# A change to a kernel

A Trainium2 kernel in raw Bass. Each change is traced through the code before it is run; then its result is given, and at the end why.

## The inputs

From the reference program:

~~~python
kernel_name = 'mk_gnn_ffn_d1_gnn_r16_0cce89'
~~~

The reference program's inputs, by name, type and shape:

~~~text
x: float32 [3125, 256]
src: int32 [103125]
dst: int32 [103125]
edge_weight1: float32 [103125, 1]
L0_gnn_mW1: float32 [513, 256]
L0_gnn_mb1: float32 [256]
L0_gnn_ln_g: float32 [256]
L0_gnn_ln_b: float32 [256]
L0_gnn_mW2: float32 [256, 256]
L0_gnn_mb2: float32 [256]
L0_gnn_uW1: float32 [512, 256]
L0_gnn_ub1: float32 [256]
L0_gnn_uW2: float32 [256, 256]
L0_gnn_ub2: float32 [256]
L0_ffn_attention_mask: float32 [8, 1, 1, 256]
L0_ffn_wr: float32 [256, 1]
L0_ffn_br: float32 [1]
L0_ffn_w1: float32 [256, 1024]
L0_ffn_b1: float32 [1024]
L0_ffn_w2: float32 [1024, 256]
L0_ffn_b2: float32 [256]
~~~

## The kernel

This version passes the check below. Parts that the changes do not touch are left out, as marked.

~~~python
from contextlib import ExitStack
import concourse.bass as bass
from concourse import mybir
# ... lines 4 to 9 stand in the diff
P = 128
NODES, D = 3125, 256
EDGES = 103125
NB = 125
BLOCKS = NODES // NB
EP = 125
EC = EDGES // EP
CHUNKS = 5
CC = EC // CHUNKS
GROUP = 6
RI = -(-CC // GROUP)
CP = RI * GROUP
GI = 31
TC = GI * GROUP
TILES = CHUNKS * TC
PAIRS = TILES // 2
GROUPS = CHUNKS * GI
PG = GROUP // 2
NPART = 2
RB = GROUP
AHEAD = 2
DRAIN = 5
H = 1024
HC = H // P
TOPK = int(0.5 * NODES) - 1
LN_EPS = 1e-5
MAGIC = 12582912.0
assert NODES == NB * BLOCKS and EDGES == EP * EC and EC == CHUNKS * CC
assert TC >= (EP * CC + BLOCKS * (P - 1)) // P and TC % 2 == 0
def build(nc, io):
    x, src, dst, ew = io["x"], io["src"], io["dst"], io["edge_weight1"]
    mW1, mb1, ln_g, ln_b = io["L0_gnn_mW1"], io["L0_gnn_mb1"], io["L0_gnn_ln_g"], io["L0_gnn_ln_b"]
    mW2, mb2 = io["L0_gnn_mW2"], io["L0_gnn_mb2"]
    uW1, ub1, uW2, ub2 = io["L0_gnn_uW1"], io["L0_gnn_ub1"], io["L0_gnn_uW2"], io["L0_gnn_ub2"]
    wr, br, w1, b1 = io["L0_ffn_wr"], io["L0_ffn_br"], io["L0_ffn_w1"], io["L0_ffn_b1"]
# ... lines 45 to 51 stand in the diff
    out_v = out.rearrange("(b p) d -> p b d", p=NB)
    with ExitStack() as whole:
        def alloc(stack, name, shape, dt):
            return stack.enter_context(nc.sbuf_tensor(name, shape, dt))
        def semaphore(stack, name):
            return stack.enter_context(nc.semaphore(name))
        h_sb = alloc(whole, "h_sb", [NB, BLOCKS, D], F32)
        identf = alloc(whole, "identf", [P, P], F32)
        exph = alloc(whole, "exph", [P, BLOCKS], F32)
# ... lines 61 to 67 stand in the diff
        identb = alloc(edge_mem, "identb", [P, P], BF16)
        iota_n = alloc(edge_mem, "iota_n", [P, P], BF16)
        iota_q = alloc(edge_mem, "iota_q", [P, TC], BF16)
        iota_f = alloc(edge_mem, "iota_f", [P, P], F32)
        q_all = alloc(edge_mem, "q_all", [P, CHUNKS * CP + AHEAD], F32)
        r_all = alloc(edge_mem, "r_all", [P, CHUNKS * CP + AHEAD], F32)
        vals_all = alloc(edge_mem, "vals_all", [P, NPART, CHUNKS * CP + AHEAD], F32)
        q_col = q_all[:, 0:CHUNKS * CP].rearrange("p (c t) -> p c t", c=CHUNKS)
        r_col = r_all[:, 0:CHUNKS * CP].rearrange("p (c t) -> p c t", c=CHUNKS)
        vals = vals_all[:, :, 0:CHUNKS * CP].rearrange("p n (c t) -> p n c t", c=CHUNKS)
        tile_block = alloc(edge_mem, "tile_block", [1, TILES], I32)
        with ExitStack() as ctx:
            def sb(name, shape, dt):
                return alloc(ctx, name, shape, dt)
            def sem(name):
                return semaphore(ctx, name)
            src_i = sb("src_i", [EP, EC], I32)
            dst_i = sb("dst_i", [EP, EC], I32)
            ew_f = sb("ew_f", [EP, EC], F32)
            f1 = sb("f1", [EP, EC], F32)
            f2 = sb("f2", [EP, EC], F32)
            blk = sb("blk", [EP, EC], BF16)
            eq = sb("eq", [EP, BLOCKS, CC], BF16)
            cum = sb("cum", [EP, BLOCKS, CC], F32)
            pos = sb("pos", [EP, CC], F32)
            zero = sb("zero", [P, 1], F32)
            cnt = sb("cnt", [EP, BLOCKS], BF16)
            sm = sb("sm", [P, 12, BLOCKS], F32)
            tb_f = sb("tb_f", [P, 2], F32)
            tb_i = sb("tb_i", [P, 2 * CHUNKS], I32)
            tid = sb("tid", [P, 2], F32)
            tri = sb("tri", [P, P], BF16)
            onesb = sb("onesb", [P, P], BF16)
            stats = sb("stats", [NB, BLOCKS, 6], F32)
            mv = sb("mv", [NB, BLOCKS, 2], F32)
            rstd = sb("rstd", [NB, BLOCKS], F32)
# ... lines 104 to 122 stand in the diff
            s_mv1 = sem("s_mv1")
            s_rstd1 = sem("s_rstd1")
            s_h = sem("s_h")
            s_hx = sem("s_hx")
            s_hT = sem("s_hT")
            s_ab = sem("s_ab")
            s_abf = sem("s_abf")
            s_bst = [sem("s_bst0"), sem("s_bst1")]
            s_bo = sem("s_bo")
            s_w2g = sem("s_w2g")
            s_c = sem("s_c")
            s_row = sem("s_row")
            s_mv_rows = sem("s_mv_rows")
            s_rows_in = sem("s_rows_in")
            s_cnt = sem("s_cnt")
            s_cntm = sem("s_cntm")
            s_cntu = sem("s_cntu")
            s_tb = sem("s_tb")
            s_tbd = sem("s_tbd")
            s_tbl = sem("s_tbl")
            block = ctx.enter_context(nc.Block())
            @block.sync
            def _(sp):
                sp.dma_start(src_i[:, :], src.rearrange("(p t) -> p t", p=EP)).then_inc(s_edges, 16)
                sp.dma_start(h_sb[:, :, :], x_v).then_inc(s_x, 16)
                sp.dma_start(wij[:, :, 0:D], mW1[0:D, :].rearrange("(k p) n -> p k n", p=P)).then_inc(s_weights, 16)
                sp.dma_start(wij[:, :, D:2 * D], mW1[D:2 * D, :].rearrange("(k p) n -> p k n", p=P)).then_inc(s_weights, 16)
                sp.dma_start(mb1_b[:, :], mb1.rearrange("(a n) -> a n", a=1).broadcast_to([P, D])).then_inc(s_weights, 16)
# ... lines 151 to 157 stand in the diff
                    sp.dma_start(b_table[b * NB:(b + 1) * NB, :], b_out[:, b % 2, :]).then_inc(s_bst[b % 2], 16)
                sp.wait_ge(s_bst[0], 16 * 13)
                sp.wait_ge(s_bst[1], 16 * 12)
            @block.scalar
# ... lines 162 to 180 stand in the diff
                    act.dma_start(tile_block_d[c, 0:P].rearrange("(p a) -> p a", a=1),
                                  tb_i[:, 2 * c:2 * c + 1]).then_inc(s_tbd, 16)
                    act.dma_start(tile_block_d[c, P:TC].rearrange("(p a) -> p a", a=1),
                                  tb_i[0:TC - P, 2 * c + 1:2 * c + 2]).then_inc(s_tbd, 16)
# ... lines 185 to 191 stand in the diff
                pool.memset(identf[:, :], 0.0).then_inc(s_pool, 1)
                pool.wait_ge(s_pool, 2)
                pool.affine_select(out=identf[:, :], in_=identf[:, :], compare_op=ALU.not_equal, fill=1.0, base=0,
                                   pattern=[[-1, P]], channel_multiplier=1).then_inc(s_pool, 1)
                pool.iota(iota_f[:, :], pattern=[[1, P]], base=0, channel_multiplier=0,
                          allow_small_or_imprecise_dtypes=True).then_inc(s_pool, 1)
                pool.iota(iota_n[:, :], pattern=[[1, P]], base=0, channel_multiplier=0,
                          allow_small_or_imprecise_dtypes=True).then_inc(s_pool, 1)
                pool.iota(iota_q[:, :], pattern=[[1, TC]], base=0, channel_multiplier=0,
                          allow_small_or_imprecise_dtypes=True).then_inc(s_pool, 1)
                pool.iota(tid[:, :], pattern=[[P, 2]], base=0, channel_multiplier=1,
                          allow_small_or_imprecise_dtypes=True).then_inc(s_pool, 1)
                pool.memset(onesb[:, :], 1.0).then_inc(s_pool, 1)
                pool.wait_ge(s_pool, 8)
                pool.affine_select(out=tri[:, :], in_=onesb[:, :], compare_op=ALU.is_gt, fill=0.0, base=0,
                                   pattern=[[1, P]], channel_multiplier=-1).then_inc(s_pool, 1)
# ... lines 208 to 216 stand in the diff
                pool.memset(vals_all[:, :, :], 0.0).then_inc(s_pool, 1)
# ... lines 218 to 224 stand in the diff
                        if b >= 2:
                            pe.wait_ge(s_hT, b - 1)
                        for k in range(2):
                            mm = pe.transpose(psX[:, b % 2, k * P:k * P + NB], h_sb[:, b, k * P:(k + 1) * P],
                                              identf[0:NB, 0:NB])
                        mm.then_inc(s_hx, 1)
                    if b >= 1:
                        a = b - 1
# ... lines 233 to 238 stand in the diff
                        mm.then_inc(s_ab, 1)
                for k in range(2):
                    mm = pe.matmul(psC[0:1, 0:D], bcol[:, k:k + 1], w2raw[:, k, :], start=(k == 0), stop=(k == 1))
                mm.then_inc(s_c, 1)
                pe.wait_ge(s_pool, 9)
                for c in range(CHUNKS):
                    pe.wait_ge(s_cnt, c + 1)
                    if c:
                        pe.wait_ge(s_cntu, c)
                    pe.matmul(psK[0:EP, 0:BLOCKS], tri[0:EP, 0:EP], cnt[:, :], start=True, stop=True)
                    pe.matmul(psK[:, 64:64 + BLOCKS], onesb[0:EP, :], cnt[:, :], start=True, stop=True).then_inc(s_cntm, 1)
            @block.vector
            def _(dve):
                links = [0]
                def link(ins):
                    links[0] += 1
                    ins.then_inc(s_dve, 1)
                    dve.wait_ge(s_dve, links[0])
                V = nc.vector
                dve.wait_ge(s_x, 16)
                for b in range(BLOCKS):
                    ins = V.bn_stats(stats[:, b, :], h_sb[:, b, :])
                link(ins)
# ... lines 262 to 275 stand in the diff
                for b in range(BLOCKS):
                    V.tensor_scalar(h_sb[:, b, :], h_sb[:, b, :], mv[:, b, 0:1], rstd[:, b:b + 1],
# ... lines 278 to 306 stand in the diff
                link(V.tensor_scalar(f2[:, :], f2[:, :], -MAGIC, None, ALU.add))
                link(V.tensor_copy(blk[:, :], f2[:, :]))
                link(V.scalar_tensor_tensor(out=f1[:, :], in0=f2[:, :], scalar=-float(NB), in1=f1[:, :],
                                            op0=ALU.mult, op1=ALU.add))
                link(V.tensor_copy(f2[:, :], dst_i[:, :]))
                link(V.tensor_scalar(f2[:, :], f2[:, :], float(P), 1.0, ALU.mult, ALU.add))
                link(V.tensor_tensor(vals[0:EP, 0, :, 0:CC], chunked(f2[:, :]), chunked(f1[:, :]), ALU.add))
                put(1, ew_f[:, :])
                for c in range(CHUNKS):
                    cols = slice(c * CC, (c + 1) * CC)
                    for b in range(BLOCKS):
                        ins = V.tensor_scalar(eq[:, b, :], blk[:, cols], float(b), None, ALU.is_equal)
                    link(ins)
                    flat = eq[:, :, :].rearrange("p b t -> p (b t)")
                    link(V.tensor_tensor_scan(cum[:, :, :].rearrange("p b t -> p (b t)"), flat, flat, 0.0,
                                              ALU.add, ALU.bypass))
                    link(V.memset(sm[0:EP, 0, 0:1], 0.0))
                    link(V.tensor_copy(sm[0:EP, 0, 1:BLOCKS], cum[:, 0:BLOCKS - 1, CC - 1]))
                    link(V.tensor_tensor(sm[0:EP, 1, :], cum[:, :, CC - 1], sm[0:EP, 0, :], ALU.subtract))
                    ins = V.tensor_copy(cnt[:, :], sm[0:EP, 1, :])
                    ins.then_inc(s_cnt, 1)
                    dve.wait_ge(s_cntm, c + 1)
                    link(V.tensor_scalar(sm[:, 2, :], psK[:, 64:64 + BLOCKS], 1.0 / P, (P - 1.0) / P - 0.498,
                                         ALU.mult, ALU.add))
                    link(V.tensor_scalar(sm[:, 2, :], sm[:, 2, :], MAGIC, None, ALU.add))
                    link(V.tensor_scalar(sm[:, 2, :], sm[:, 2, :], -MAGIC, None, ALU.add))
                    link(V.tensor_tensor_scan(sm[:, 3, :], sm[:, 2, :], sm[:, 2, :], 0.0, ALU.add, ALU.bypass))
                    link(V.tensor_tensor(sm[:, 4, :], sm[:, 3, :], sm[:, 2, :], ALU.subtract))
                    link(V.scalar_tensor_tensor(out=sm[0:EP, 5, :], in0=sm[0:EP, 4, :], scalar=float(P),
                                                in1=psK[0:EP, 0:BLOCKS], op0=ALU.mult, op1=ALU.add))
                    ins = V.scalar_tensor_tensor(out=sm[0:EP, 6, :], in0=sm[0:EP, 5, :], scalar=-1.0,
                                                 in1=sm[0:EP, 0, :], op0=ALU.add, op1=ALU.subtract)
                    ins.then_inc(s_cntu, 1)
                    dve.wait_ge(s_cntu, c + 1)
                    for b in range(BLOCKS):
                        ins = V.scalar_tensor_tensor(out=cum[:, b, :], in0=cum[:, b, :], scalar=sm[0:EP, 6, b:b + 1],
                                                     in1=eq[:, b, :], op0=ALU.add, op1=ALU.mult)
                    link(ins)
                    link(V.tensor_reduce(pos[:, :], cum[:, :, :].rearrange("p b t -> p t b"), AX_X, ALU.add))
                    q = q_col[0:EP, c, 0:CC]
                    link(V.tensor_scalar(q, pos[:, :], 1.0 / P, -0.498, ALU.mult, ALU.add))
                    link(V.tensor_scalar(q, q, MAGIC, None, ALU.add))
                    link(V.tensor_scalar(q, q, -MAGIC, None, ALU.add))
                    link(V.scalar_tensor_tensor(out=r_col[0:EP, c, 0:CC], in0=q, scalar=-float(P), in1=pos[:, :],
                                                op0=ALU.mult, op1=ALU.add))
                    for n in range(2):
                        link(V.tensor_scalar(sm[:, 7, :], sm[:, 3, :], tid[:, n:n + 1], None, ALU.is_le))
                        link(V.tensor_reduce(tb_f[:, n:n + 1], sm[:, 7, :], AX_X, ALU.add))
                    V.tensor_scalar(tb_i[:, 2 * c:2 * c + 2], tb_f[:, :], BLOCKS - 1.0, None, ALU.min).then_inc(s_tb, 1)
                    dve.wait_ge(s_tb, c + 1)
        with ExitStack() as ctx:
            def sb(name, shape, dt):
                return alloc(ctx, name, shape, dt)
            def sem(name):
                return semaphore(ctx, name)
            loc = sb("loc", [P, TILES], F32)
            idx = sb("idx", [P, TILES], I32)
            idx_pair = sb("idx_pair", [P, PG, 2], I32)
            ewp = sb("ewp", [P, TILES, 3], BF16)
            or_ = sb("or_", [P, RB, P], F32)
            oq = sb("oq", [P, RB, NPART, TC], F32)
            zerob = sb("zerob", [P, P], BF16)
# ... lines 369 to 375 stand in the diff
            act1 = sb("act1", [P, PG, 2, D], F32)
            normed = sb("normed", [P, PG, 2, D], F32)
            nT = sb("nT", [P, PG, 2, 2, P], F32)
            msg = sb("msg", [P, PG, 2, D], F32)
            stat6 = sb("stat6", [P, PG, 2, 6], F32)
            meanvar = sb("meanvar", [P, PG, 2, 2], F32)
            vare = sb("vare", [P, PG, 2], F32)
            neg_mean = sb("neg_mean", [P, PG, 2], F32)
            rstd_e = sb("rstd_e", [P, PG, 2], F32)
            shift = sb("shift", [P, PG, 2], F32)
            psR = ctx.enter_context(nc.psum_tensor("psR", [P, 512], F32))
            psT = ctx.enter_context(nc.psum_tensor("psT", [P, 1024], BF16))
            psH = ctx.enter_context(nc.psum_tensor("psH", [P, 2, D], F32))
            psM = ctx.enter_context(nc.psum_tensor("psM", [P, 2, 2, P], F32))
            ps2 = ctx.enter_context(nc.psum_tensor("ps2", [P, 2, D], F32))
            psG = ctx.enter_context(nc.psum_tensor("psG", [P, 2, D], F32))
            s_clear = sem("s_clear")
            s_rready = sem("s_rready")
            s_rused = sem("s_rused")
            s_rdone = sem("s_rdone")
            s_fin = sem("s_fin")
            s_sorted = sem("s_sorted")
            s_oh = sem("s_oh")
            s_turned = sem("s_turned")
            s_ohT = sem("s_ohT")
            s_gather = [[sem(f"s_gather{j}{n}") for n in range(2)] for j in range(PG)]
            s_idx = sem("s_idx")
            s_first = sem("s_first")
            s_hid = sem("s_hid")
            s_act1 = sem("s_act1")
            s_bn = sem("s_bn")
            s_mv = sem("s_mv")
            s_eps = sem("s_eps")
            s_pow = sem("s_pow")
            s_rstd = sem("s_rstd")
# ... lines 411 to 418 left out
            block = ctx.enter_context(nc.Block())
# ... lines 420 to 427 left out
            def run_slots(eng, prepare, slot, route, route_begin, route_end):
# ... lines 429 to 435 left out
                def group(g, routed=None):
                    prepare(g)
                    for jp in range(PG):
                        slot(g * PG + jp, g, jp, None if routed is None else routed)
# ... lines 440 to 451 left out
                for jp in range(PG):
                    slot(PAIRS + jp, GROUPS, jp, None)
                prepare(GROUPS + 1)
                for jp in range(DRAIN - PG):
                    slot(PAIRS + PG + jp, GROUPS + 1, jp, None)
# ... lines 457 to 459 left out
            def _(pool):
# ... lines 461 to 464 left out
                def slot(s, g, jp, routed):
                    if has(s, 0):
                        need(pool, s_hid, s - 2)
                        pool.tensor_copy(idx_pair[:, jp, :], idx[:, bass.ds(g * GROUP + 2 * jp, 2)]).then_inc(s_idx, 1)
                        need_apart(pool, (s_idx, s + 1))
                        for n in range(2):
                            pool.indirect_dma_start(
                                g_rows[:, jp, n, :], None, b_table[:, :],
                                bass.IndirectOffsetOnAxis(ap=idx_pair[:, jp, n:n + 1], axis=0)).then_inc(s_gather[jp][n], 16)
                    if has(s, 2):
                        k = (jp - 2) % PG
# ... lines 476 to 485 left out
            def _(act):
                def slot(s, g, jp, routed):
                    k2 = (jp - 2) % PG
# ... lines 489 to 492 left out
                    if has(s, 3):
                        act.wait_ge(s_rstd, s - 2)
                        need(act, s_nx, s - 5)
                        for n in range(2):
                            ins = nc.scalar.activation(normed[:, jp, n, :], act1[:, jp, n, :], ACT.Identity,
                                                       scale=rstd_e[:, jp, n:n + 1], bias=shift[:, jp, n:n + 1])
                        ins.then_inc(s_norm, 1)
                    if has(s, 1):
                        k = (jp - 1) % PG
                        act.wait_ge(s_turned, s)
                        need(act, s_first, s - 3)
                        nc.scalar.activation(ohT[:, k, :, :], psT[:, 0:2 * P].rearrange("p (n e) -> p n e", n=2),
                                             ACT.Copy).then_inc(s_ohT, 1)
                    if has(s, 2):
                        act.wait_ge(s_oh, s - 1)
                        need(act, s_sum, s - 4)
                        nc.scalar.activation(ohf[:, k2, :, :], ohb[:, k2, :, 0:NB], ACT.Copy).then_inc(s_ohf, 1)
                    if has(s, 4):
                        k = (jp - 1) % PG
# ... lines 512 to 514 left out
                    if has(s, 3):
                        act.wait_ge(s_nx, s - 2)
                        need(act, s_second, s - 5)
                        nc.scalar.activation(nT[:, jp, :, :, :], psM[:, :, :, :], ACT.Copy).then_inc(s_nT, 1)
                run_slots(act, lambda g: None, slot, lambda rc, j: None, lambda c: None, lambda c: None)
            @block.tensor
            def _(pe):
                regs = [pe.alloc_register(f"pe_block{n}") for n in range(GROUP)]
                iota_zero = iota_q[:, :].unsqueeze(1).broadcast_to([P, NPART, TC])
                def route_begin(c):
                    if isinstance(c, int):
                        pe.wait_ge(s_clear, 1)
                    else:
                        pe.wait_ge(s_sorted, c)
                    pe.matmul(psR[:, 0:NPART * TC], zerob[0:EP, :], iota_zero[0:EP, :, :], start=True, stop=False)
                def route_end(c):
                    pe.matmul(psR[:, 0:NPART * TC], zerob[0:EP, :], iota_zero[0:EP, :, :], start=False,
                              stop=True).then_inc(s_rdone, 1)
                def route(rc, j):
                    pe.wait_ge(s_rready, rc + 1)
                    pe.matmul(psR[:, 0:NPART * TC], or_[0:EP, j % RB, :], oq[0:EP, j % RB, :, :],
                              start=False, stop=False).then_inc(s_rused, 1)
                def prepare(g):
                    lo = g * GROUP - 4
                    n0 = 0
                    if isinstance(lo, int) and lo < 0:
                        n0, lo = -lo, 0
                    n1 = GROUP
                    if isinstance(g, int) and g * GROUP - 4 + n1 > TILES:
                        n1 = TILES - (g * GROUP - 4)
                    if n1 > n0:
                        pe.reg_load(regs[n0:n1], tile_block[0:1, bass.ds(lo, n1 - n0)])
                def slot(s, g, jp, routed):
                    if has(s, 2):
                        k = (jp - 2) % PG
                        pe.wait_ge(s_ohT, s - 1)
# ... lines 551 to 560 stand in the diff
                        pe.wait_ge(s_oh, s)
                        need(pe, s_ohT, s - 1)
                        for n in range(2):
                            mm = pe.transpose(psT[:, n * P:(n + 1) * P], ohb[:, k, n, :], identb[:, :])
                        mm.then_inc(s_turned, 1)
                    if has(s, 5):
                        k = (jp - 2) % PG
                        pe.wait_ge(s_msg, s - 4)
                        pe.wait_ge(s_ohf, s - 4)
                        need(pe, s_agg, 2 * s - 10)
                        for n in range(2):
                            mm = pe.matmul(psG[0:NB, n, :], ohf[:, k, n, :], msg[:, k, n, :], start=True, stop=True)
                        mm.then_inc(s_sum, 1)
                    if has(s, 4):
                        k = (jp - 1) % PG
                        pe.wait_ge(s_nT, s - 3)
                        need(pe, s_msg, s - 4)
                        for n in range(2):
                            pe.matmul(ps2[:, n, :], ones3[:, :], c_rows[:, :], start=True, stop=False)
                            for q in range(2):
                                mm = pe.matmul(ps2[:, n, :], nT[:, k, n, q, :], w2g[:, q, :],
                                               start=False, stop=(q == 1))
                        mm.then_inc(s_second, 1)
                    if has(s, 3):
                        pe.wait_ge(s_norm, s - 2)
                        need(pe, s_nT, s - 3)
                        for n in range(2):
                            for q in range(2):
                                mm = pe.transpose(psM[:, n, q, :], normed[:, jp, n, q * P:(q + 1) * P], identf[:, :])
                        mm.then_inc(s_nx, 1)
                    if routed is not None:
                        route(routed + 2 * jp, 2 * jp)
                        route(routed + 2 * jp + 1, 2 * jp + 1)
                run_slots(pe, prepare, slot, route, route_begin, route_end)
            @block.vector
            def _(dve):
# ... lines 597 to 599 left out
                def one_hot_r(rc, j):
                    need(dve, s_rused, rc - RB + 1)
                    V.tensor_scalar(or_[0:EP, j % RB, :], iota_n[0:EP, :], r_all[0:EP, bass.ds(rc, 1)], None,
                                    ALU.is_equal)
                def one_hot_q(rc, j):
                    c_t = bass.ds(rc, 1)
                    for n in range(NPART):
                        ins = V.tensor_scalar(oq[0:EP, j % RB, n, :], iota_q[0:EP, :], q_all[0:EP, c_t],
                                              vals_all[0:EP, n, c_t], ALU.is_equal, ALU.mult)
                    ins.then_inc(s_rready, 1)
# ... lines 610 to 617 left out
                def route_end(c):
                    dve.wait_ge(s_rdone, c + 1)
                    cols = bass.ds(c * TC, TC)
                    if not isinstance(c, int):
                        dve.wait_ge(s_fin, c * 8)
                    def link(n, ins):
                        ins.then_inc(s_fin, 1)
                        dve.wait_ge(s_fin, c * 8 + n)
# ... lines 626 to 629 left out
                    link(5, V.tensor_tensor(ew_r[:, 0, :], psR[:, TC:2 * TC], ewp[:, cols, 0], ALU.subtract))
                    link(6, V.tensor_copy(ewp[:, cols, 1], ew_r[:, 0, :]))
                    link(7, V.tensor_tensor(ew_r[:, 1, :], ew_r[:, 0, :], ewp[:, cols, 1], ALU.subtract))
# ... lines 633 to 635 left out
                def prepare(g):
# ... lines 637 to 640 left out
                    if n0 < GROUP:
# ... lines 642 to 644 left out
                        dve.reg_load(regs[n0:n1], tile_block[0:1, bass.ds(lo, n1 - n0)])
                def slot(s, g, jp, routed):
                    if has(s, 2):
                        k = (jp - 2) % PG
# ... lines 649 to 653 left out
                        V.tensor_tensor(hid[:, k, :, :], psH[:, :, :], g_rows[:, k, :, :], ALU.add).then_inc(s_hid, 1)
# ... lines 655 to 663 left out
                    if has(s, 2):
                        need_apart(dve, (s_bn, 2 * s - 2), (s_rstd, s - 4))
                        for n in range(2):
                            ins = V.bn_aggr(meanvar[:, k, n, :], stat6[:, k, n, :])
                        ins.then_inc(s_mv, 1)
                    def add(n):
# ... lines 670 to 673 left out
                        room = agg[:, bass.ds(b, 1), :].rearrange("p a n -> p (a n)")
# ... lines 675 to 679 left out
                    if has(s, 0):
                        need_apart(dve, (s_turned, s - 2), (s_ohf, s - 2))
                        for n in range(2):
                            t = g * GROUP + 2 * jp + n
                            V.tensor_scalar(ohb[:, jp, n, 0:NB], iota_n[:, 0:NB], loc[:, bass.ds(t, 1)], None,
                                            ALU.is_equal)
                        V.tensor_copy(ohb[:, jp, :, NB:P], ewp[:, bass.ds(g * GROUP + 2 * jp, 2), :]).then_inc(s_oh, 1)
# ... lines 687 to 689 left out
        edge_mem.close()
        x_sb = alloc(whole, "x_sb", [NB, BLOCKS, D], F32)
        wts = (alloc(whole, "uw1", [P, 4, D], F32), alloc(whole, "uw2", [P, 2, D], F32),
               alloc(whole, "ub1c", [P, 2], F32), alloc(whole, "ub2b", [P, D], F32), alloc(whole, "wrb", [P, D], F32),
               alloc(whole, "brb", [P, 1], F32), alloc(whole, "w1s", [P, 2, H], F32), alloc(whole, "b1c", [P, HC], F32),
               alloc(whole, "w2s", [P, HC, D], F32), alloc(whole, "b2r", [1, D], F32))
        with nc.Block() as block:
            @block.sync
            def _(sp):
                def bc(v):
                    return v.rearrange("(a n) -> a n", a=1)
                todo = [(x_sb[:, :, :], x_v), (wts[0][:, :, :], uW1.rearrange("(k p) n -> p k n", p=P)),
                        (wts[1][:, :, :], uW2.rearrange("(k p) n -> p k n", p=P)),
                        (wts[2][:, :], ub1.rearrange("(k p) -> p k", p=P)),
                        (wts[3][:, :], bc(ub2).broadcast_to([P, D])),
                        (wts[4][:, :], wr.rearrange("n a -> a n").broadcast_to([P, D])),
                        (wts[5][:, :], bc(br).broadcast_to([P, 1])),
# ... lines 707 to 710 left out
                for to, frm in todo:
                    sp.dma_start(to, frm, allow_slow_non_contiguous=True).then_inc(s_late, 16)
                sp.wait_ge(s_late, 16 * len(todo))
        node_phase(nc, io, out_v, x_sb, h_sb, agg, identf, exph, score_d, wts)
def node_phase(nc, io, out_v, x_sb, h_sb, agg, identf, exph, score_d, wts):
    with ExitStack() as ctx:
        def sb(name, shape, dt):
            return ctx.enter_context(nc.sbuf_tensor(name, shape, dt))
        def sem(name):
            return ctx.enter_context(nc.semaphore(name))
        def bank(name):
            return ctx.enter_context(nc.psum_tensor(name, [P, 512], F32))
# ... lines 723 to 726 left out
        CUT = (0, 320, GN)
# ... lines 728 to 768 left out
        s_row = sem("s_row_n")
# ... lines 770 to 781 left out
        block = ctx.enter_context(nc.Block())
# ... lines 783 to 794 left out
        def at(ap, b, n=1):
            v = ap[:, bass.ds(b, n), :] if len(ap.shape) == 3 else ap[:, bass.ds(b, n)]
            return v.rearrange("p a n -> p (a n)") if len(ap.shape) == 3 else v
        @block.sync
        def _(sp):
            sp.wait_ge(s_score, NG)
            sp.dma_start(score_d.rearrange("b p -> p b"), score[:, :], allow_slow_non_contiguous=True).then_inc(s_scd, 16)
            sp.wait_ge(s_scd, 16)
            sp.dma_start(row[:, :], score_d.rearrange("(a b) p -> a (b p)", a=1).broadcast_to([NB, NODES])).then_inc(s_row, 16)
            for g in range(NG):
                sp.wait_ge(s_fin, g + 1)
                sp.dma_start(out_v[:, g * GB:(g + 1) * GB, :], x_sb[:, g * GB:(g + 1) * GB, :]).then_inc(s_out, 16)
            sp.wait_ge(s_out, 16 * NG)
        @block.gpsimd
        def _(pool):
# ... lines 810 to 815 left out
            pool.tensor_tensor(x_sb[:, :, :], x_sb[:, :, :], ub2b[0:NB, :].unsqueeze(1).broadcast_to([NB, BLOCKS, D]),
# ... lines 817 to 846 left out
        def _(act):
            def body(g):
                for k in range(GB):
# ... lines 850 to 853 left out
                    nc.scalar.activation(fT[:, :, k * NB:(k + 1) * NB],
                                         psX[k % 2][:, :].rearrange("p (q n) -> p q n", q=4)[:, :, 0:NB],
                                         ACT.Copy).then_inc(s_fT, 1)
# ... lines 857 to 865 left out
            def out_rows(g):
                for k in range(GB):
                    b = g * GB + k - GB
                    act.wait_ge(s_z, b + 1)
                    nc.scalar.activation(at(agg, b), psY[k % 2][0:NB, 0:D], ACT.Copy).then_inc(s_Y, 1)
            def body2(g):
                for k in range(GB):
# ... lines 873 to 876 left out
                    nc.scalar.activation(x2T[:, :, k * NB:(k + 1) * NB],
                                         psX[k % 2][:, 0:2 * P].rearrange("p (q n) -> p q n", q=2)[:, :, 0:NB],
                                         ACT.Copy).then_inc(s_x2T, 1)
# ... lines 880 to 891 left out
        def _(pe):
            pe.wait_ge(s_con, 4)
            def turn(g):
                for k in range(GB):
# ... lines 896 to 898 left out
                    for q in range(4):
                        mm = pe.transpose(psX[k % 2][:, q * P:q * P + NB], stage[:, k, q, :], identf[0:NB, 0:NB])
                    mm.then_inc(s_fx, 1)
            def first(g):
                pe.wait_ge(s_fT, g * GB + GB)
                for f in range(2):
                    for n in range(2):
                        o = 2 * f + n
                        need(pe, s_u1, g * 4 + o - 1)
                        for q in range(4):
                            mm = pe.matmul(psU[o % 2][:, 0:CUT[n + 1] - CUT[n]], uw1[:, q, f * P:(f + 1) * P],
                                           fT[:, q, CUT[n]:CUT[n + 1]], start=(q == 0), stop=(q == 3))
                        mm.then_inc(s_u, 1)
            def second(g):
                pe.wait_ge(s_u1, g * 4)
                for k in range(GB):
                    b = g * GB + k - GB
                    need(pe, s_x1, before(b, k) + 1)
                    for q in range(2):
                        mm = pe.matmul(psY[k % 2][0:NB, 0:D], u1[:, q, k * NB:(k + 1) * NB], uw2[:, q, :],
                                       start=(q == 0), stop=(q == 1))
                    mm.then_inc(s_y, 1)
# ... lines 921 to 927 left out
            def turn2(g):
                for k in range(GB):
# ... lines 930 to 932 left out
                    for q in range(2):
                        mm = pe.transpose(psX[k % 2][:, q * P:q * P + NB], stage2[:, k, q, :], identf[0:NB, 0:NB])
                    mm.then_inc(s_gx, 1)
            def first2(g):
                pe.wait_ge(s_x2T, g * GB + GB)
                for hc in range(HC):
                    for n in range(2):
                        o = 2 * hc + n
                        need(pe, s_g, g * 2 * HC + o - 1)
                        for q in range(2):
                            mm = pe.matmul(psU[o % 2][:, 0:CUT[n + 1] - CUT[n]], w1s[:, q, hc * P:(hc + 1) * P],
                                           x2T[:, q, CUT[n]:CUT[n + 1]], start=(q == 0), stop=(q == 1))
                        mm.then_inc(s_f, 1)
            def second2(g):
                pe.wait_ge(s_g, g * 2 * HC)
                for k in range(GB):
# ... lines 949 to 951 left out
                    for hc in range(HC):
                        mm = pe.matmul(psY[k % 2][0:NB, 0:D], gT[:, hc, k * NB:(k + 1) * NB], w2s[:, hc, :],
                                       start=False, stop=(hc == HC - 1))
                    mm.then_inc(s_z, 1)
# ... lines 956 to 962 left out
        def _(dve):
# ... lines 964 to 970 left out
            def finish(g):
# ... lines 972 to 979 left out
                for k in range(GB):
                    b = g * GB + k - GB
                    ins = V.bn_stats(stat[:, k, :], at(x_sb, b))
                ins.then_inc(s_st, 1)
                dve.wait_ge(s_st, g)
                dve.sem_inc(s_apart, 1)
                for k in range(GB):
                    ins = V.bn_aggr(mv[:, k, :], stat[:, k, :])
                ins.then_inc(s_mvn, 1)
# ... lines 989 to 991 left out
                for k in range(GB):
                    b = g * GB + k - GB
                    ins = V.tensor_scalar(x2s[:, k, :], at(x_sb, b), mv[:, k, 0:1], rs[:, k:k + 1],
                                          ALU.subtract, ALU.mult)
                ins.then_inc(s_x2, 1)
# ... lines 997 to 1009 left out
            def link(ins):
                links[0] += 1
                ins.then_inc(s_rank, 1)
                dve.wait_ge(s_rank, links[0])
            dve.wait_ge(s_row, 16)
# ... lines 1015 to 1032 left out
            for g in range(NG):
                dve.wait_ge(s_sum, g + 1)
                for k in range(GB):
                    b = g * GB + k
                    dve.wait_ge(s_Y, b + 1)
                    ins = V.scalar_tensor_tensor(out=x_sb[:, b, :], in0=agg[:, b, :], scalar=coef[:, b:b + 1],
                                                 in1=x_sb[:, b, :], op0=ALU.mult, op1=ALU.add)
                ins.then_inc(s_fin, 1)
# ... lines 1041 to 1043 left out
def kernel(**inputs):
# ... lines 1045 to 1049 left out
    for name in _INS:
        a = np.ascontiguousarray(inputs[name])
        arrays[f"in_{name}"] = a
        io[name] = nc.dram_tensor(f"in_{name}", a.shape, mybir.dt.from_np(a.dtype), kind="ExternalInput").ap()
    io["out"] = nc.dram_tensor("out_0", (NODES, D), F32, kind="ExternalOutput").ap()
# ... lines 1055 to 1057 left out
~~~

## The check

Each version is built for the chip and then run in the instruction-level simulator with its race detector on. The run must end, and the outputs must be finite and agree with the reference within bounds. A version can fail by a data race, a semaphore race, a deadlock, NaN or inf, wrong values, a read of memory that it has not written, or a refusal by the build. The simulator fills memory that was never written with NaN and refuses most reads of bytes that still belong to an earlier tile.

## Change 1, to the kernel above

~~~diff
--- before.py
+++ after.py
@@ -4,6 +4,7 @@
 F32 = mybir.dt.float32
 BF16 = mybir.dt.bfloat16
 I32 = mybir.dt.int32
+F32R = mybir.dt.float32r
 ALU = mybir.AluOpType
 ACT = mybir.ActivationFunctionType
 AX_X = mybir.AxisListType.X
@@ -45,7 +46,6 @@
     w2, b2, out = io["L0_ffn_w2"], io["L0_ffn_b2"], io["out"]
     b_table = nc.dram_tensor("b_table", (NODES, D), F32, kind="Internal").ap()
     tile_block_d = nc.dram_tensor("tile_block_d", (CHUNKS, TC), I32, kind="Internal").ap()
-    w_row_d = nc.dram_tensor("w_row_d", (1, 3 * D), BF16, kind="Internal").ap()
     c_row_d = nc.dram_tensor("c_row_d", (1, 3 * D), BF16, kind="Internal").ap()
     score_d = nc.dram_tensor("score_d", (BLOCKS, NB), F32, kind="Internal").ap()
     x_v = x.rearrange("(b p) d -> p b d", p=NB)
@@ -61,7 +61,7 @@
         agg = alloc(whole, "agg", [NB, BLOCKS, D], F32)
         s_late = semaphore(whole, "s_late")
         edge_mem = ExitStack()
-        a_sb = alloc(edge_mem, "a_sb", [P, BLOCKS, 3, D], BF16)
+        a_sb = alloc(edge_mem, "a_sb", [P, BLOCKS, 2, D], F32R)
         w2g = alloc(edge_mem, "w2g", [P, 2, D], F32)
         c_rows = alloc(edge_mem, "c_rows", [3, D], BF16)
         ones3 = alloc(edge_mem, "ones3", [3, P], BF16)
@@ -104,19 +104,24 @@
             hT = sb("hT", [P, 2, 2, P], F32)
             wij = sb("wij", [P, 2, 2 * D], F32)
             mb1_b = sb("mb1_b", [P, D], F32)
-            res = sb("res", [NB, 3, D], F32)
+            res = sb("res", [NB, D], F32)
             b_out = sb("b_out", [NB, 2, D], F32)
             w2raw = sb("w2raw", [P, 2, D], F32)
             gcol = sb("gcol", [P, 2], F32)
             bcol = sb("bcol", [P, 2], F32)
             rowf = sb("rowf", [1, 4, D], F32)
-            rowb = sb("rowb", [1, 2, 3, D], BF16)
+            rowb = sb("rowb", [1, 3, D], BF16)
+            WP = 96
+            w_last = sb("w_last", [P, D], F32)
+            w_parts = sb("w_parts", [P, 2, D], F32R)
             psX = ctx.enter_context(nc.psum_tensor("psX", [P, 2, 512], F32))
             psAB = ctx.enter_context(nc.psum_tensor("psAB", [P, 2, 512], F32))
             psC = ctx.enter_context(nc.psum_tensor("psC", [P, 512], F32))
             psK = ctx.enter_context(nc.psum_tensor("psK", [P, 512], F32))
             s_x = sem("s_x")
             s_edges = sem("s_edges")
+            s_last = sem("s_last")
+            s_wrows = sem("s_wrows")
             s_weights = sem("s_weights")
             s_pool = sem("s_pool")
             s_dve = sem("s_dve")
@@ -151,7 +156,7 @@
                 sp.dma_start(w2raw[:, :, :], mW2.rearrange("(k p) n -> p k n", p=P)).then_inc(s_weights, 16)
                 sp.dma_start(gcol[:, :], ln_g.rearrange("(k p) -> p k", p=P), allow_slow_non_contiguous=True).then_inc(s_weights, 16)
                 sp.dma_start(bcol[:, :], ln_b.rearrange("(k p) -> p k", p=P), allow_slow_non_contiguous=True).then_inc(s_weights, 16)
-                sp.dma_start(rowf[0:1, 0, :], mW1[2 * D:2 * D + 1, :]).then_inc(s_weights, 16)
+                sp.dma_start(w_last[WP:P, :], mW1[2 * D:2 * D + 1, :].broadcast_to([P - WP, D])).then_inc(s_last, 16)
                 sp.dma_start(rowf[0:1, 1, :], mb2.rearrange("(a n) -> a n", a=1)).then_inc(s_weights, 16)
                 for b in range(BLOCKS):
                     sp.wait_ge(s_bo, b + 1)
@@ -162,19 +167,26 @@
             def _(act):
                 act.dma_start(dst_i[:, :], dst.rearrange("(p t) -> p t", p=EP)).then_inc(s_edges, 16)
                 act.dma_start(ew_f[:, :], ew.rearrange("(p t) a -> p (t a)", p=EP)).then_inc(s_edges, 16)
+                act.wait_ge(s_pool, 14)
+                for b in range(BLOCKS):
+                    nc.scalar.activation(a_sb[WP:P, b, :, :], w_parts[WP:P, :, :], ACT.Copy).then_inc(s_wrows, 1)
+                def b_rows(b):
+                    act.wait_ge(s_ab, b + 1)
+                    if b >= 2:
+                        act.wait_ge(s_bst[b % 2], 16 * (b // 2))
+                    nc.scalar.activation(b_out[:, b % 2, :], psAB[0:NB, b % 2, D:2 * D], ACT.Copy).then_inc(s_bo, 1)
                 for b in range(BLOCKS):
                     act.wait_ge(s_hx, b + 1)
                     if b >= 2:
                         act.wait_ge(s_ab, b - 1)
                     nc.scalar.activation(hT[:, b % 2, :, 0:NB], psX[:, b % 2, 0:2 * P].rearrange(
                         "p (k n) -> p k n", k=2)[:, :, 0:NB], ACT.Copy).then_inc(s_hT, 1)
-                act.wait_ge(s_row, 2)
-                act.dma_start(w_row_d, rowb[0:1, 0, :, :].rearrange("a k n -> a (k n)")).then_inc(s_mv_rows, 16)
-                act.dma_start(c_row_d, rowb[0:1, 1, :, :].rearrange("a k n -> a (k n)")).then_inc(s_mv_rows, 16)
-                act.wait_ge(s_mv_rows, 32)
-                for k in range(3):
-                    act.dma_start(a_sb[NB + k:NB + k + 1, :, :, :].rearrange("p b k n -> p b (k n)"),
-                                  w_row_d.unsqueeze(1).broadcast_to([1, BLOCKS, 3 * D])).then_inc(s_rows_in, 16)
+                    if b >= 1:
+                        b_rows(b - 1)
+                b_rows(BLOCKS - 1)
+                act.wait_ge(s_row, 1)
+                act.dma_start(c_row_d, rowb[0:1, :, :].rearrange("a k n -> a (k n)")).then_inc(s_mv_rows, 16)
+                act.wait_ge(s_mv_rows, 16)
                 act.dma_start(c_rows[:, :], c_row_d.rearrange("a (k n) -> (a k) n", k=3)).then_inc(s_rows_in, 16)
                 act.wait_ge(s_tb, CHUNKS)
                 for c in range(CHUNKS):
@@ -185,7 +197,7 @@
                 act.wait_ge(s_tbd, 32 * CHUNKS)
                 act.dma_start(tile_block[:, :], tile_block_d.rearrange("(a c) t -> a (c t)", a=1)).then_inc(s_tbl, 16)
                 act.wait_ge(s_tbl, 16)
-                act.wait_ge(s_rows_in, 64)
+                act.wait_ge(s_rows_in, 16)
             @block.gpsimd
             def _(pool):
                 pool.memset(exph[:, :], -0.5).then_inc(s_pool, 1)
@@ -208,9 +220,16 @@
                 pool.tensor_copy(identb[:, :], identf[:, :]).then_inc(s_pool, 1)
                 pool.memset(ones3[:, :], 1.0).then_inc(s_pool, 1)
                 pool.memset(zero[:, :], 0.0).then_inc(s_pool, 1)
+                pool.wait_ge(s_last, 16)
+                pool.wait_ge(s_pool, 12)
+                pool.tensor_copy(w_parts[WP:P, 0, :], w_last[WP:P, :]).then_inc(s_pool, 1)
+                pool.wait_ge(s_pool, 13)
+                pool.tensor_tensor(w_parts[WP:P, 1, :], w_last[WP:P, :], w_parts[WP:P, 0, :],
+                                   ALU.subtract).then_inc(s_pool, 1)
+                pool.wait_ge(s_pool, 14)
                 pool.wait_ge(s_mv1, 1)
                 pool.tensor_scalar(rstd[:, :], mv[:, :, 1], LN_EPS, None, ALU.add).then_inc(s_pool, 1)
-                pool.wait_ge(s_pool, 13)
+                pool.wait_ge(s_pool, 15)
                 pool.tensor_tensor(rstd[:, :], rstd[:, :], exph[0:NB, :], ALU.pow).then_inc(s_rstd1, 1)
                 pool.memset(q_all[:, :], 0.0).then_inc(s_pool, 1)
                 pool.memset(r_all[:, :], 0.0).then_inc(s_pool, 1)
@@ -218,7 +237,7 @@
             @block.tensor
             def _(pe):
                 pe.wait_ge(s_pool, 3)
-                pe.wait_ge(s_weights, 16 * 8)
+                pe.wait_ge(s_weights, 16 * 7)
                 for b in range(BLOCKS + 1):
                     if b < BLOCKS:
                         pe.wait_ge(s_h, b + 1)
@@ -233,6 +252,7 @@
                         pe.wait_ge(s_hT, a + 1)
                         if a >= 2:
                             pe.wait_ge(s_abf, a - 1)
+                            pe.wait_ge(s_bo, a - 1)
                         for k in range(2):
                             mm = pe.matmul(psAB[0:NB, a % 2, :], hT[:, a % 2, k, 0:NB], wij[:, k, :],
                                            start=(k == 0), stop=(k == 1))
@@ -262,14 +282,7 @@
                 for b in range(BLOCKS):
                     ins = V.bn_aggr(mv[:, b, :], stats[:, b, :])
                 ins.then_inc(s_mv1, 1)
-                def split_row(n, source):
-                    link(V.tensor_copy(rowb[0:1, n, 0, :], source))
-                    link(V.tensor_tensor(rowf[0:1, 2, :], source, rowb[0:1, n, 0, :], ALU.subtract))
-                    link(V.tensor_copy(rowb[0:1, n, 1, :], rowf[0:1, 2, :]))
-                    link(V.tensor_tensor(rowf[0:1, 3, :], rowf[0:1, 2, :], rowb[0:1, n, 1, :], ALU.subtract))
-                    V.tensor_copy(rowb[0:1, n, 2, :], rowf[0:1, 3, :]).then_inc(s_row, 1)
-                dve.wait_ge(s_weights, 16 * 8)
-                split_row(0, rowf[0:1, 0, :])
+                dve.wait_ge(s_weights, 16 * 7)
                 for k in range(2):
                     V.tensor_scalar(w2g[:, k, :], w2raw[:, k, :], gcol[:, k:k + 1], None, ALU.mult).then_inc(s_w2g, 1)
                 dve.wait_ge(s_rstd1, 1)
@@ -278,29 +291,27 @@
                                     ALU.subtract, ALU.mult).then_inc(s_h, 1)
                 def tables(b):
                     dve.wait_ge(s_ab, b + 1)
-                    if b >= 2:
-                        dve.wait_ge(s_bst[b % 2], 16 * (b // 2))
-                    V.tensor_copy(b_out[:, b % 2, :], psAB[0:NB, b % 2, D:2 * D]).then_inc(s_bo, 1)
-                    link(V.tensor_tensor(res[:, 0, :], psAB[0:NB, b % 2, 0:D], mb1_b[0:NB, :], ALU.add))
-                    link(V.tensor_copy(a_sb[0:NB, b, 0, :], res[:, 0, :]))
-                    link(V.tensor_tensor(res[:, 1, :], res[:, 0, :], a_sb[0:NB, b, 0, :], ALU.subtract))
-                    link(V.tensor_copy(a_sb[0:NB, b, 1, :], res[:, 1, :]))
-                    link(V.tensor_tensor(res[:, 2, :], res[:, 1, :], a_sb[0:NB, b, 1, :], ALU.subtract))
-                    ins = V.tensor_copy(a_sb[0:NB, b, 2, :], res[:, 2, :])
+                    link(V.tensor_tensor(res[:, :], psAB[0:NB, b % 2, 0:D], mb1_b[0:NB, :], ALU.add))
+                    dve.wait_ge(s_wrows, b + 1)
+                    link(V.tensor_copy(a_sb[0:NB, b, 0, :], res[:, :]))
+                    ins = V.tensor_tensor(a_sb[0:NB, b, 1, :], res[:, :], a_sb[0:NB, b, 0, :], ALU.subtract)
                     ins.then_inc(s_abf, 1)
                     dve.wait_ge(s_abf, b + 1)
                 for b in range(BLOCKS):
                     tables(b)
                 dve.wait_ge(s_c, 1)
                 link(V.tensor_tensor(rowf[0:1, 1, :], psC[0:1, 0:D], rowf[0:1, 1, :], ALU.add))
-                dve.wait_ge(s_row, 1)
-                split_row(1, rowf[0:1, 1, :])
+                link(V.tensor_copy(rowb[0:1, 0, :], rowf[0:1, 1, :]))
+                link(V.tensor_tensor(rowf[0:1, 2, :], rowf[0:1, 1, :], rowb[0:1, 0, :], ALU.subtract))
+                link(V.tensor_copy(rowb[0:1, 1, :], rowf[0:1, 2, :]))
+                link(V.tensor_tensor(rowf[0:1, 3, :], rowf[0:1, 2, :], rowb[0:1, 1, :], ALU.subtract))
+                V.tensor_copy(rowb[0:1, 2, :], rowf[0:1, 3, :]).then_inc(s_row, 1)
                 def chunked(ap):
                     return ap.rearrange("p (c t) -> p c t", c=CHUNKS)
                 def put(n, source):
                     V.tensor_copy(vals[0:EP, n, :, 0:CC], chunked(source))
                 dve.wait_ge(s_edges, 48)
-                dve.wait_ge(s_pool, 16)
+                dve.wait_ge(s_pool, 18)
                 link(V.tensor_copy(f1[:, :], src_i[:, :]))
                 link(V.tensor_scalar(f2[:, :], f1[:, :], 1.0 / NB, -(NB // 2) / NB, ALU.mult, ALU.add))
                 link(V.tensor_scalar(f2[:, :], f2[:, :], MAGIC, None, ALU.add))
@@ -369,7 +380,7 @@
             rec = sb("rec", [P, 2, TC], I32)
             ew_r = sb("ew_r", [P, 2, TC], F32)
             ohb = sb("ohb", [P, PG, 2, P], BF16)
-            ohT = sb("ohT", [P, PG, 2, P], BF16)
+            ohT = sb("ohT", [P, PG, 2, P], F32R)
             ohf = sb("ohf", [P, PG, 2, NB], F32)
             g_rows = sb("g_rows", [P, PG, 2, D], F32)
             hid = sb("hid", [P, PG, 2, D], F32)
@@ -551,10 +562,10 @@
                         need(pe, s_hid, s - 2)
                         for n in range(2):
                             b = pe.snap(regs[2 * jp + n], min_val=0, max_val=BLOCKS - 1)
-                            for part in range(3):
-                                mm = pe.matmul(psH[:, n, :], ohT[:, k, n, :],
-                                               a_sb[:, bass.ds(b, 1), part, :].rearrange("p a n -> p (a n)"),
-                                               start=(part == 0), stop=(part == 2))
+                            for part in range(2):
+                                rows = a_sb[:, bass.ds(b, 1), part, :].rearrange("p a n -> p (a n)")
+                                mm = pe.matmul(psH[:, n, :], ohT[:, k, n, :], rows,
+                                               start=(part == 0), stop=(part == 1))
                         mm.then_inc(s_first, 1)
                     if has(s, 1):
                         k = (jp - 1) % PG
~~~

### Trace

1. The diff, in order.
 - `F32R` is added; `w_row_d` is dropped.
 - `a_sb` goes from 3 BF16 parts to 2 F32R parts.
 - `res` and `rowb` shrink. `w_last`, `w_parts`, `s_last` and `s_wrows` are new.
 - SP loads the last row of `mW1` into `w_last[96:128]` on `s_last`.
 - ACT fills `a_sb[96:128]`, takes over the `b_out` copy from `psAB`, and sends only `c_row_d`.
 - Pool makes `w_parts`; its `s_pool` counts move by 2.
 - PE waits 7 weights, and also `s_bo` before reusing a `psAB` slot.
 - DVE loses the first `split_row` and the `b_out` copy; `tables` writes two parts.
 - `ohT` becomes F32R; the first matmul runs two parts into `psH`.

2. Space. `a_sb` is 25·2·256·4 = 51200 bytes, up from 38400. The tensors held through the edge phase come to about 124416 bytes. The sort scope adds about 67290, giving 191.7 kB. The slot scope adds about 73050, giving 197.5 kB. The usable figure in the Trainium skill is about 208 KiB, or 212992 bytes, so both scopes fit with over 15 kB spare.

3. Weight count. The remaining increments on `s_weights` are two for `wij`, then `mb1_b`, `w2raw`, `gcol`, `bcol` and `rowf[1]`: seven. Both waits say `16 * 7`. The row that left went to `s_last`, which has one DMA and one wait of 16. Closed.

4. `s_pool`. The increments run: exph 1, identf 2 and 3, iotas 4 to 6, tid 7, onesb 8, tri 9, identb 10, ones3 11, zero 12. Then `w_parts[...,0]` 13, `w_parts[...,1]` 14, rstd 15, q_all 16, r_all 17, vals_all 18. The subtract waits for 13, ACT waits for 14, the pow for 15, and DVE for 18. Every constant agrees.

5. Who writes rows 125 to 127 of `a_sb`? ACT writes partitions 96 to 127 of every block from `w_parts[96:128]`, incrementing `s_wrows` per block. DVE waits `s_wrows, b + 1` before `a_sb[0:NB, b, 0, :]`, so partitions 96 to 124 are overwritten afterwards and 125 to 127 keep the weight row. Transposed `ohb` columns 125 to 127 are the three `ewp` parts, so each multiplies the weight row, as intended. `w_last` is read only at 96 to 127, which its DMA wrote. No unwritten byte is read.

6. Values and operand types. The parts are A rounded to F32R and the residual, summed in PSUM by `start=(part == 0), stop=(part == 1)`. `ohT` holds 0, 1 and BF16 values. Both matmul operands are F32R, written as F32R by ACT or DVE. The output is 256 fp32 columns, inside a bank. The Trainium skill does not say how many bits F32R keeps; a residual part should recover most of what the first loses. Nothing printed shows a refusal.

7. Does ACT's new interleaving deadlock? For b = 0, ACT copies hT and `s_hT` = 1. At b = 1 PE transposes block 1, then multiplies a = 0 with no reuse wait, so `s_ab` = 1; ACT copies hT for block 1 and runs `b_rows(0)`. At b = 3, a = 2 needs `s_abf` ≥ 1 and `s_bo` ≥ 1, which `tables(0)` and `b_rows(0)` supply. For the last block, `b_rows(24)` needs `s_ab` 25 and `s_bst[0]` ≥ 192, meaning the twelve earlier even blocks, all sent by SP. DVE's `s_wrows` waits come from ACT work done before its hT loop, and that work needs only Pool and `s_last`. Nothing circles.

8. `b_out` reuse. `b_rows(2)` waits `s_bst[0]` ≥ 16, the store of block 0. Only one store per semaphore is in flight, because the next follows the next `s_bo`. Closed.

9. The row chain. DVE writes three parts of `rowb`, raising `s_row` to 1; ACT waits 1, stores, waits `s_mv_rows` 16 and loads `c_rows`, then waits `s_rows_in` 16. Each count has one DMA behind it. Links order the DVE chain.

10. Neighbours in `psAB`. It is `[P, 2, 512]` F32, so slot `b % 2` is 2048 bytes: exactly one bank. Previously DVE alone read both halves. Now ACT reads `psAB[0:NB, b % 2, D:2 * D]` after `act.wait_ge(s_ab, b + 1)`, and DVE reads `psAB[0:NB, b % 2, 0:D]` after `dve.wait_ge(s_ab, b + 1)`. The question is whether anything orders those two reads.

11. For b = 0, ACT's waits are `s_pool` ≥ 14, `s_hx` and `s_ab` ≥ 1; DVE's in `tables`, before its read, is `s_ab` ≥ 1. DVE's first `tables` operation does not wait on `s_bo`, and `b_rows` does not wait on `s_abf`. For b = 12 the extra ACT wait is `s_bst[0]` ≥ 96, again an older block. PE's pair of waits, `s_abf` and `s_bo`, protects only its overwrite two blocks later. So both engines may read one bank, in the same four quadrants, at once. The columns are disjoint, yet the Trainium skill's PSUM page says a ScalarE read with a VectorE read on one bank and quadrant collides, disjoint columns included, and returns wrong data. Nothing closes this.

12. Weighing. Counts, space, coverage of `a_sb` and liveness hold. The one open place is the pair of unordered reads of the same `psAB` bank, possible at every block. No bytes are written there, so a detector that counts only conflicts with a write would let it through, and that leaves real uncertainty. By the bank rule, the forecast is a PSUM bank conflict between `b_rows(b)` and `tables(b)`, first possible at block 0.

Verdict before the run: it fails with a data race (chance of passing: 45 in 100).

### Result

The version failed with a data race.

~~~text
PsumBankConflict: PSUM bank conflict (core 0): Activation READ(psAB) and the earlier DVE READ(psAB) both use PSUM bank 2, partitions 0-31, and nothing orders them: the earlier instruction is DVE instruction #78 and engine Activation is only synchronized with DVE instructions through #54.
Prior Instruction I-669 : DVE TensorTensor wait:S[s_ab]>=1 out=[dt.float32@res_set:[[256, 125], [1, 256]]] in=[dt.float32@psAB_set:[[1024, 125], [1, 256]], dt.float32@mb1_b_set:[[256, 125], [1, 256]]] op=AluOpType.add  update:S[s_dve]++1
Current Instruction I-149 : ACT Activation wait:S[s_ab]>=1 out=[dt.float32@b_out_set:[[512, 125], [1, 256]]] in=[dt.float32@psAB_set+256:[[1024, 125], [1, 256]], 0, 1, 0] func=ActivationFunctionType.Copy  update:S[s_bo]++1
~~~

## Trying a fix

Step 11 found it: I-149 is the `b_out` copy in `b_rows`, I-669 the `res` add in `tables`, DVE #78. Both wait only for `s_ab` >= 1; Activation is synchronized through #54. `b_rows(b)` must wait for `s_abf` >= b + 1, which already closes `tables(b)`.

~~~diff
--- before.py
+++ after.py
@@ -173,4 +173,5 @@
                 def b_rows(b):
                     act.wait_ge(s_ab, b + 1)
+                    act.wait_ge(s_abf, b + 1)
                     if b >= 2:
                         act.wait_ge(s_bst[b % 2], 16 * (b // 2))
~~~

The new wait puts ACT's read of each `psAB` slot after DVE's, and PE's existing waits cover the reuse. `tables(b)` needs only `s_ab`, and `s_wrows` raised before ACT's loop, so no circle forms. DVE waits for each `s_abf` count before its next, so the increments are ordered. Space is unchanged. The remaining risk is a hidden fault in the F32R operands or values, reached only now; it weighs less than the closed ordering. Chance of passing: 84 in 100.

The patched version passed the check.

The run confirms that with `act.wait_ge(s_abf, b + 1)` the build, race detector and values pass; the patched version was not run on a chip. The patch cures the fault. It gives up the overlap of `b_rows(b)` with `tables(b)`, and waits for the two `a_sb` writes too, though only the `psAB` read needed ordering. "must wait for `s_abf`" is too strong: DVE waiting for `s_bo` >= b + 1 before its read would order the pair too.

## Why change 1 failed

The deciding rule is in the Trainium skill's PSUM page: a ScalarE read with a VectorE read on one bank and quadrant collides, disjoint columns included. In the kernel before the change DVE made both reads, and the rule is between two different engines. On a chip an overlap in time raises `PSUM_COLLISION` and mostly returns wrong data (not run).

The trace in hindsight. The forecast was right. Steps 10 and 11 decided it, and they hold: step 10 asked what orders the two reads, and step 11 applied the disjoint-columns clause. The result settles the doubt in step 12: the checker does count two reads of one bank. Whether F32R keeps enough bits, left open in step 6, is settled by the patched version for this check only.

To carry over. When a change moves a PSUM access to another engine, check whether that access and one by a different engine share a bank and at least one quadrant with nothing that orders them; disjoint columns and the absence of a write do not excuse it.
